# A change to a kernel

A Trainium2 kernel in raw Bass. Each change is traced through the code before it is run; then its result is given, and at the end why.

## The inputs

From the reference program:

~~~python
kernel_name = 'mk_xattn_seq_d2_seqx_r4_306c3e'
~~~

The reference program's inputs, by name, type and shape:

~~~text
x: float32 [128, 128, 256]
ctx_1024: float32 [128, 128, 256]
L0_xattn_ln1_g: float32 [256]
L0_xattn_ln1_b: float32 [256]
L0_xattn_sa_wq: float32 [256, 256]
L0_xattn_sa_bq: float32 [256]
L0_xattn_sa_wk: float32 [256, 256]
L0_xattn_sa_bk: float32 [256]
L0_xattn_sa_wv: float32 [256, 256]
L0_xattn_sa_bv: float32 [256]
L0_xattn_sa_wo: float32 [256, 256]
L0_xattn_sa_bo: float32 [256]
L0_xattn_ln2_g: float32 [256]
L0_xattn_ln2_b: float32 [256]
L0_xattn_ca_wq: float32 [256, 256]
L0_xattn_ca_bq: float32 [256]
L0_xattn_ca_wk: float32 [256, 256]
L0_xattn_ca_bk: float32 [256]
L0_xattn_ca_wv: float32 [256, 256]
L0_xattn_ca_bv: float32 [256]
L0_xattn_ca_wo: float32 [256, 256]
L0_xattn_ca_bo: float32 [256]
L0_xattn_ln3_g: float32 [256]
L0_xattn_ln3_b: float32 [256]
L0_xattn_fc1_w: float32 [256, 1024]
L0_xattn_fc1_b: float32 [1024]
L0_xattn_fc2_w: float32 [1024, 256]
L0_xattn_fc2_b: float32 [256]
L1_xattn_trans_W: float32 [512, 256]
L1_xattn_trans_b: float32 [256]
~~~

## The kernel

This version passes the check below. Parts that the changes do not touch are left out, as marked.

~~~python
from contextlib import ExitStack
import numpy as np
import concourse.bass as bass
from concourse import mybir
F32 = mybir.dt.float32
F32R = mybir.dt.float32r
BF16 = mybir.dt.bfloat16
ALU = mybir.AluOpType
ACT = mybir.ActivationFunctionType
AX_X = mybir.AxisListType.X
P = 128
TILES = 128
E = 256
KC = E // P
H = 16
HD = E // H
FF = 1024
FC = FF // P
G = 4
# ... lines 20 to 26 stand in the diff
    ctx = ExitStack()
    with ctx:
        def sb(name, shape, dt=F32):
            return ctx.enter_context(nc.sbuf_tensor(name, shape, dt))
# ... lines 31 to 46 left out
        w_hi = {k: sb(f"w_{k}_hi", [P, *v], F32R) for k, v in wshapes.items()}
        w_lo = {k: sb(f"w_{k}_lo", [P, *v], F32R) for k, v in wshapes.items()}
# ... lines 49 to 53 left out
        bias_ckv = sb("bias_ckv", [P, 2 * E])
        bias_cq = sb("bias_cq", [P, E])
# ... lines 56 to 61 left out
        c_in = [rows_in[:, U + i, :] for i in range(U)]
        xt_hi = sb("xt_hi", [P, KC, P], F32R)
        xt_lo = sb("xt_lo", [P, KC, P], F32R)
        ct_hi = [sb(f"ct_hi{i}", [P, KC, P], F32R) for i in range(U)]
        ct_lo = [sb(f"ct_lo{i}", [P, KC, P], F32R) for i in range(U)]
        cw = [sb(f"cw{i}", [P, E]) for i in range(U)]
# ... lines 68 to 71 left out
        kct_hi = sb("kct_hi", [P, G, P], F32R)
        kct_lo = sb("kct_lo", [P, G, P], F32R)
        skt_hi = sb("skt_hi", [P, G, P], F32R)
# ... lines 75 to 83 stand in the diff
        kcd = sb("kcd", [P, H, 2, HD])
        x2t_hi = sb("x2t_hi", [P, KC, P], F32R)
        x2t_lo = sb("x2t_lo", [P, KC, P], F32R)
        h3t_hi = sb("h3t_hi", [P, KC, M * P], F32R)
        h3t_lo = sb("h3t_lo", [P, KC, M * P], F32R)
# ... lines 89 to 91 left out
        x3 = sb("x3", [P, E])
# ... lines 93 to 102 left out
        qs = {c: sb(f"qs_{c}", [P, H, 2, HD], F32R) for c in "sc"}
        qt = dict.fromkeys("sc", sb("qt", [P, G, G, P], F32R))
        nm = {c: sb(f"nm_{c}", [P, G, 32], F32R) for c in "sc"}
        mdiag = dict.fromkeys("sc", sb("mdiag", [P, G, P], F32R))
# ... lines 107 to 113 stand in the diff
        at_lo = dict.fromkeys("sc", sb("at_lo", [P, KC, P], F32R))
        mask_f, mask_tf = osb["s"][:, 0, :], osb["s"][:, 1, :]
        xres = {"s": [sb(f"xres_s{i}", [P, E]) for i in range(2)], "c": [sb("xres_c", [P, E])] * 2}
        x1 = sb("x1", [P, E])
        x2 = sb("x2", [P, E])
        xhat = [sb("xhat0", [P, E])] + [sb("xhat1", [P, E])] * 2
        bst = [sb(f"bst{n}", [P, 6]) for n in range(3)]
        bmv = [sb(f"bmv{n}", [P, 2]) for n in range(3)]
# ... lines 122 to 128 stand in the diff
        st_scaled, st_split, st_cst, st_bmm, st_setup = sem("st_scaled"), sem("st_split"), sem("st_cst"), sem("st_bmm"), sem("st_setup")
        st_ones = sem("st_ones")
        st_hi, st_badd = sem("st_hi"), sem("st_badd")
# ... lines 132 to 138 stand in the diff
                 "fatt", "trfa", "fatt_t", "fy", "fpre", "ftan", "fout", "x2b")
        s = {n: sem("s_" + n) for n in names}
        per_chain = ("qs_hi", "qs_lo", "trq", "qt", "sc", "nm", "trm", "mdiag", "sct", "exp", "pv", "osb", "tro",
                     "rinv", "att", "tra", "at_hi", "at_lo", "y", "x", "xres")
        sc_ = {c: {n: sem(f"s_{c}_{n}") for n in per_chain} for c in "sc"}
        ln_s = [{n: sem(f"s_ln{k}_{n}") for n in ("st", "mv", "var", "rstd", "xhat")} for k in range(3)]
        BIAS_BANKS = [A0, A1, B0, C0, sc[:, 0, :]]
        F1_BANKS = [C0, B0, A0, A1]
        def tile_of(dram, index):
            if isinstance(index, int):
# ... lines 149 to 155 stand in the diff
        def lds(at):
            return 16 * (at[0] + at[1] // U + 1)
        wjobs = [("sqk", "L0_xattn_sa_wq", 0, 0.25, 0, E), ("sqk", "L0_xattn_sa_wk", 0, 1.0, E, E),
                 ("sv", "L0_xattn_sa_wv", 0, 1.0, 0, E), ("so", "L0_xattn_sa_wo", None, 1.0, 0, E),
# ... lines 160 to 171 left out
        def live(at):
            return not isinstance(at[0], int) or 0 <= U * at[0] + at[1] < TILES
        def steps(eng, slot):
            for u in range(U):
                slot(0, u)
            with eng.Fori(1, TILES // U - 1) as i:
                for u in range(U):
                    slot(i, u)
# ... lines 180 to 190 stand in the diff
            def row(dst, name):
                sp.dma_start(dst, d[name].partition_broadcast(P)).then_inc(ld_cst, 16)
            for dst, src in ((ident[:, :], d["c_ident"]), (rope_c[:, :], d["c_rope_c"]), (rope_s[:, :], d["c_rope_s"]),
                             (mask_f, d["c_mask"]), (mask_tf, d["c_mask_t"]), (dmask[:, :], d["c_dmask"])):
                sp.dma_start(dst, src).then_inc(ld_cst, 16)
# ... lines 196 to 208 left out
            for j in range(len(wjobs)):
                if j >= 2:
                    sp.wait_ge(st_split, j - 1)
                    if j - 2 in LN_JOBS:
                        sp.wait_ge(st_bmm, LN_JOBS.index(j - 2) + 1)
# ... lines 214 to 218 left out
                sp.dma_start(wview(j)[0], src_ap.rearrange("(k p) n -> p k n", p=P)).then_inc(ld_w[j % 2], 16)
            def load(at):
                if not live(at):
                    return
                r = at[1] % U
                src = at[0] * U + at[1]
# ... lines 225 to 240 stand in the diff
                sp.wait_ge(q, 16 * TILES // 2)
        @block.tensor
        def _(pe):
            pe.wait_ge(st_cst, 1)
            for m, j in enumerate(LN_JOBS):
                pe.wait_ge(ld_w[j % 2], 16 * (j // 2 + 1))
                raw, ln = wview(j)[0], wjobs[j][2]
                if wjobs[j][0] == "f1":
                    for c in range(FC):
                        for k in range(KC):
                            mm = pe.matmul(BIAS_BANKS[m][:, c:c + 1], raw[:, k, c * P:(c + 1) * P], ln_b[:, ln, k:k + 1],
                                           start=(k == 0), stop=(k == KC - 1))
                else:
                    for k in range(KC):
                        mm = pe.matmul(BIAS_BANKS[m][:, 0:E], ln_brep[:, ln, k, :], raw[:, k, :],
                                       start=(k == 0), stop=(k == KC - 1))
                mm.then_inc(st_bmm, 1)
            pe.wait_ge(st_setup, 1)
            def transposes(out, src, count):
                for k in range(count):
                    t = pe.transpose(out[:, k * P:(k + 1) * P], src[:, k * P:(k + 1) * P], ident[:, :])
                return t
            def split3(out, a_hi, a_lo, b_hi, b_lo, k, first, last):
# ... lines 264 to 304 stand in the diff
                mm.then_inc(s["kvc"], 1)
            def trq(c, at):
                pe.wait_ge(sc_[c]["qs_hi"], n(at))
# ... lines 308 to 324 stand in the diff
            def causal_mask(mask):
                for b in range(G):
                    pe.matmul(sc[:, b, :].rearrange("p (g k) -> p g k", g=G), ident_bf[:, :],
                              mask[:, :].unsqueeze(1).broadcast_to([P, G, P]), start=True, stop=False,
                              skip_group_check=True)
            def scores(c, at):
                kh = keys_of(c, at)[0]
# ... lines 332 to 340 stand in the diff
                    for b in range(G):
                        mm = pe.matmul(sc[:, g, b * P:(b + 1) * P], qt[c][:, g, b, :], kh[:, g, :],
                                       start=(b == 0 and c == "c"), stop=(b == G - 1), skip_group_check=True)
                    mm.then_inc(sc_[c]["sc"], 1)
            def trm(c, at):
                pe.wait_ge(sc_[c]["nm"], n(at))
# ... lines 347 to 362 stand in the diff
                              stop=False, skip_group_check=True)
                for g in range(G):
                    for kk in (kh, kl):
                        mm = pe.matmul(sc[:, g, :], kk[:, g, :], qt[c][:, g, :, :].rearrange("p b q -> p (b q)"),
                                       start=False, stop=(kk is kl), skip_group_check=True)
# ... lines 368 to 377 stand in the diff
                    for b in range(G):
                        mm = pe.matmul(bank_of[c]["pv"][32 * b:32 * b + 32, g * P:(g + 1) * P],
                                       vaug[c][at[1] % 2][:, G * g + b, :], pt[c][:, g, b, :], start=True, stop=True,
                                       skip_group_check=True)
# ... lines 382 to 387 stand in the diff
                transposes(bank_of[c]["a"], att[c][:, :, :].rearrange("p h e -> p (h e)"), KC)\
                    .then_inc(sc_[c]["tra"], 1)
            def y(c, at):
# ... lines 391 to 393 left out
                for k in range(KC):
                    mm = split3(bank_of[c]["y"][:, 0:E], at_hi[c][:, k, :], at_lo[c][:, k, :], w_hi[w][:, k, :],
                                w_lo[w][:, k, :], k, k == 0, k == KC - 1)
                mm.then_inc(sc_[c]["y"], 1)
            def trx2(at):
                pe.wait_ge(ln_s[1]["xhat"], n(at))
                transposes(B0, xhat[1][:, :], KC).then_inc(s["trx2"], 1)
            def qc(at):
                pe.wait_ge(s["x2t_hi"], n(at))
                pe.wait_ge(s["x2t_lo"], n(at))
                for k in range(KC):
                    mm = split3(B0[:, 0:E], x2t_hi[:, k, :], x2t_lo[:, k, :], w_hi["cq"][:, k, :],
                                w_lo["cq"][:, k, :], k, k == 0, k == KC - 1)
                mm.then_inc(s["qc"], 1)
            def trx3(at):
# ... lines 409 to 424 stand in the diff
                                    w_lo["f1"][:, kk, c * P:(c + 1) * P], h3t_hi[:, kk, :], h3t_lo[:, kk, :],
                                    kk, kk == 0, kk == KC - 1)
                    if c % 2:
                        mm.then_inc(s["f1"], 1)
            def f2(at):
                j = at[1] % M
                gd = 2 * at[0] + at[1] // M + 1
                pe.wait_ge(s["hid_hi"], FP * gd)
                pe.wait_ge(s["hid_lo"], FP * gd)
                need(pe, s["fpre"], n(at, 0))
                for c in range(FC):
                    mm = split3(C0[:, 0:E], hid_hi[:, c, j * P:(j + 1) * P], hid_lo[:, c, j * P:(j + 1) * P],
                                w_hi["f2"][:, c, :], w_lo["f2"][:, c, :], c, c == 0, c == FC - 1)
                mm.then_inc(s["f2"], 1)
            def trf(at):
                pe.wait_ge(s["x3"], n(at))
                transposes(C0, x3[:, :], KC).then_inc(s["trf"], 1)
            def fs(at):
# ... lines 443 to 445 left out
                for k in range(KC):
                    mm = split3(C0[:, 0:P], x3t_hi[:, k, :], x3t_lo[:, k, :], ch[:, k, :], cl[:, k, :],
                                k, k == 0, k == KC - 1)
                mm.then_inc(s["fs"], 1)
# ... lines 450 to 452 left out
            def fy(at):
                pe.wait_ge(s["fatt_t"], n(at))
                pe.wait_ge(s["cw"], n(at))
                pe.matmul(C0[:, 0:E], fatt_t[:, :], cw[at[1] % U][:, :], start=True, stop=False, skip_group_check=True)
                for k in range(KC):
                    mm = split3(C0[:, 0:E], x3t_hi[:, k, :], x3t_lo[:, k, :], w_hi["t1"][:, k, :],
# ... lines 459 to 496 stand in the diff
        def _(dve):
            def sub(out, a, hi, signal):
                dve.tensor_tensor(out, a, hi.bitcast(F32), ALU.subtract).then_inc(signal, 1)
# ... lines 500 to 537 left out
            def layernorm(k, src, at):
# ... lines 539 to 544 left out
                dve.tensor_scalar(xhat[k][:, :], src, bmv[k][:, 0:1], rstd[k][:, 0:1], ALU.subtract, ALU.mult)\
                    .then_inc(q["xhat"], 1)
            def ln1(at):
                if not live(at):
                    return
# ... lines 550 to 561 stand in the diff
                v = src.rearrange("p (h s e) -> p h s e", s=2, e=HD // 2)
                o = out2.rearrange("p (h s e) -> p h s e", s=2, e=HD // 2)
                nh = width // HD
                for half in range(2):
                    w = dve.tensor_tensor(o[:, :, half, :], v[:, :, 1 - half, :],
# ... lines 567 to 574 stand in the diff
                need(dve, rsin_used, count)
                rotate(rsin[:, 0:width], t[:, :], sig_b, width)
                dve.wait_ge(sig_b, n(at))
                dve.wait_ge(sig_a, n(at))
# ... lines 579 to 585 stand in the diff
                need(dve, sc_["c"]["pv"], n(at, -1))
                dve.wait_ge(s["kvc"], n(at))
                dve.tensor_tensor(vaug["c"][at[1] % 2][:, :, 0:HD], A1[:, E:2 * E].rearrange("p (h e) -> p h e", e=HD),
                                  bias_ckv[:, E:2 * E].rearrange("p (h e) -> p h e", e=HD), ALU.add)\
                    .then_inc(s["v_c"], 1)
            def qs_lo(c, at):
                dve.wait_ge(sc_[c]["qs_hi"], n(at))
                src = (qkf[:, 0:E] if c == "s" else qcf[:, :]).rearrange("p (h e) -> p h e", e=HD)
                sub(qs[c][:, :, 1, :], src, qs[c][:, :, 0, :], sc_[c]["qs_lo"])
            def skt_lo_(at):
                dve.wait_ge(s["skt_hi"], n(at))
                sub(skt_lo[:, :, :], A1[:, :].rearrange("p (k q) -> p k q", q=P), skt_hi[:, :, :], s["skt_lo"])
            def kct_lo_(at):
                dve.wait_ge(s["kct_hi"], n(at))
                sub(kct_lo[:, :, :], A0[:, :].rearrange("p (k q) -> p k q", q=P), kct_hi[:, :, :], s["kct_lo"])
            def maxima(c, at):
                for half in (slice(0, 2), slice(2, 4)):
                    dve.wait_ge(sc_[c]["sc"], G * n(at, 0) + half.stop)
                    w = dve.tensor_reduce(nm[c][:, half, 0:G], sc[:, half, :].rearrange("p g (b k) -> p g b k", b=G),
                                          AX_X, ALU.max, negate=True)
                w.then_inc(sc_[c]["nm"], 1)
            def mdiag_(c, at):
                dve.wait_ge(sc_[c]["trm"], n(at))
                dve.tensor_tensor(mdiag[c][:, :, :], bank_of[c]["m"][:, 0:P].unsqueeze(1).broadcast_to([P, G, P]),
                                  dmask[:, :].unsqueeze(2).broadcast_to([P, G, P]), ALU.mult)\
                    .then_inc(sc_[c]["mdiag"], 1)
# ... lines 612 to 619 left out
            def at_lo_(c, at):
                dve.wait_ge(sc_[c]["at_hi"], n(at))
                sub(at_lo[c][:, :, :], bank_of[c]["a"][:, 0:E].rearrange("p (k q) -> p k q", k=KC), at_hi[c][:, :, :],
                    sc_[c]["at_lo"])
# ... lines 624 to 633 left out
            def x2t_lo_(at):
                dve.wait_ge(s["x2t_hi"], n(at))
                sub(x2t_lo[:, :, :], B0[:, 0:E].rearrange("p (k q) -> p k q", k=KC), x2t_hi[:, :, :], s["x2t_lo"])
            def h3t_lo_(at):
                j = at[1] % M
                dve.wait_ge(s["h3t_hi"], n(at))
                sub(h3t_lo[:, :, j * P:(j + 1) * P], B0[:, 0:E].rearrange("p (k q) -> p k q", k=KC),
                    h3t_hi[:, :, j * P:(j + 1) * P], s["h3t_lo"])
            def hid_lo_(i, u):
# ... lines 643 to 645 left out
                for c in range(FP):
                    dve.wait_ge(s["hid_hi"], FP * (gd - 1) + c + 1)
                    sub(hid_lo[:, 2 * c:2 * c + 2, :], hid[c % 2][:, :, :], hid_hi[:, 2 * c:2 * c + 2, :], s["hid_lo"])
            def x3_(at):
                dve.wait_ge(s["f2"], n(at))
                dve.wait_ge(s["x2b"], n(at))
                need(dve, s["fout"], n(at, 0))
                dve.tensor_tensor(x3[:, :], C0[:, 0:E], x2b[at[1] % U][:, :], ALU.add).then_inc(s["x3"], 1)
            def x3t_lo_(at):
                dve.wait_ge(s["x3t_hi"], n(at))
                sub(x3t_lo[:, :, :], C0[:, 0:E].rearrange("p (k q) -> p k q", k=KC), x3t_hi[:, :, :], s["x3t_lo"])
            def fmax_(at):
                dve.wait_ge(s["fs"], n(at))
                dve.tensor_reduce(fmax[:, :], C0[:, 0:P], AX_X, ALU.max, negate=True).then_inc(s["fmax"], 1)
            def fatt_(at):
                dve.wait_ge(s["fexp"], n(at))
                dve.reciprocal(frec[:, :], fsum[:, :]).then_inc(s["frec"], 1)
                dve.wait_ge(s["frec"], n(at))
                dve.tensor_scalar(fatt[:, :], fexp[:, :], frec[:, 0:1], None, ALU.mult).then_inc(s["fatt"], 1)
            def fpre_(at):
                dve.wait_ge(s["fy"], n(at))
# ... lines 667 to 705 stand in the diff
        @block.scalar
        def _(act):
# ... lines 708 to 720 stand in the diff
                src = (qkf[:, 0:E] if c == "s" else qcf[:, :]).rearrange("p (h e) -> p h e", e=HD)
                copy(qs[c][:, :, 0, :], src, sc_[c]["qs_hi"])
            def twice(dst, src, at, ready, used, signal):
                act.wait_ge(ready, n(at))
                need(act, used, n(at, 0))
                v = src.rearrange("p (h e) -> p h e", e=HD).unsqueeze(2).broadcast_to([P, H, 2, HD])
                copy(dst[:, :, :, :], v, signal)
# ... lines 728 to 736 stand in the diff
                w.then_inc(sc_[c]["qt"], 1)
            def skt_hi_(at):
                act.wait_ge(s["trk"], n(at))
                need(act, sc_["s"]["sct"], G * n(at, 0))
                copy(skt_hi[:, :, :], A1[:, :].rearrange("p (k q) -> p k q", q=P), s["skt_hi"])
            def kct_hi_(at):
                act.wait_ge(s["trkc"], n(at))
# ... lines 744 to 757 stand in the diff
                       .then_inc(sc_[c]["exp"], 1)
            def osb_(c, at):
                act.wait_ge(sc_[c]["pv"], n(at))
                copy(osb[c][:, :, :].rearrange("p g q -> p (g q)"), bank_of[c]["pv"][:, :], sc_[c]["osb"])
            def at_hi_(c, at):
                act.wait_ge(sc_[c]["tra"], n(at))
                copy(at_hi[c][:, :, :], bank_of[c]["a"][:, 0:E].rearrange("p (k q) -> p k q", k=KC), sc_[c]["at_hi"])
            def x2t_hi_(at):
                act.wait_ge(s["trx2"], n(at))
                copy(x2t_hi[:, :, :], B0[:, 0:E].rearrange("p (k q) -> p k q", k=KC), s["x2t_hi"])
            def h3t_hi_(at):
                j = at[1] % M
                act.wait_ge(s["trx3"], n(at))
                if j == 0:
                    need(act, s["f1"], FP * (2 * at[0] + at[1] // M))
                copy(h3t_hi[:, :, j * P:(j + 1) * P], B0[:, 0:E].rearrange("p (k q) -> p k q", k=KC), s["h3t_hi"])
            def gelus(i, u):
                gd = group(i, u)
                if gd is None:
                    return
                for c in range(FC):
# ... lines 779 to 781 left out
                    act.activation(hid[c // 2 % 2][:, c % 2, :], F1_BANKS[c // 2][:, c % 2 * M * P:(c % 2 + 1) * M * P],
                                   ACT.Gelu_apprx_tanh, bias=bias_f1[:, c:c + 1]).then_inc(s["gelu"], 1)
            def x3t_hi_(at):
                act.wait_ge(s["trf"], n(at))
                copy(x3t_hi[:, :, :], C0[:, 0:E].rearrange("p (k q) -> p k q", k=KC), s["x3t_hi"])
            def fexp_(at):
                act.wait_ge(s["fmax"], n(at))
                act.activation(fexp[:, :], C0[:, 0:P], ACT.Exp, bias=fmax[:, 0:1], accum_out=fsum[:, :])\
                   .then_inc(s["fexp"], 1)
            def fatt_t_(at):
                act.wait_ge(s["trfa"], n(at))
                copy(fatt_t[:, :], C0[:, 0:P], s["fatt_t"])
            def ftan_(at):
# ... lines 795 to 824 stand in the diff
        def _(pool):
            pool.wait_ge(st_setup, 1)
            def cosines(at, out, t, width, ready, signal, used, used2):
                pool.wait_ge(ready, n(at))
# ... lines 829 to 832 left out
                pool.tensor_tensor(out[:, :].rearrange("p (h e) -> p h e", e=HD),
                                   t[:, :].rearrange("p (h e) -> p h e", e=HD),
                                   rope_c[:, :].unsqueeze(1).broadcast_to([P, nh, HD]), ALU.mult).then_inc(signal, 1)
            def rstd_(k, at):
# ... lines 837 to 843 left out
            def xres_s(at):
                if not live(at):
                    return
                pool.wait_ge(ld_x[at[1] % U], lds(at))
# ... lines 848 to 850 left out
            def xres_c(at):
                pool.wait_ge(sc_["s"]["x"], n(at))
                need(pool, sc_["c"]["x"], n(at, 0))
                pool.tensor_tensor(xres["c"][at[1] % 2][:, :], x1[:, :], bias_co[:, :], ALU.add)\
# ... lines 855 to 861 stand in the diff
                if gd is None:
                    return
                need(pool, s["f2"], n((i, u - FUSE_LAG)))
                for c in range(FP):
                    pool.wait_ge(s["gelu"], FC * (gd - 1) + 2 * c + 2)
                    pool.tensor_tensor(hid_hi[:, 2 * c:2 * c + 2, :], hid[c % 2][:, :, :],
                                       ones_f[:, :].unsqueeze(1).broadcast_to([P, 2, M * P]), ALU.mult).then_inc(s["hid_hi"], 1)
            def fout_(at):
                pool.wait_ge(s["ftan"], n(at))
# ... lines 871 to 891 stand in the diff
    inv = (f(1.0) / f(10000.0) ** (np.arange(0, HD, 2, dtype=f) / f(HD))).astype(f)
# ... lines 893 to 914 left out
~~~

## The check

Each version is built for the chip and then run in the instruction-level simulator with its race detector on. The run must end, and the outputs must be finite and agree with the reference within bounds. A version can fail by a data race, a semaphore race, a deadlock, NaN or inf, wrong values, a read of memory that it has not written, or a refusal by the build. The simulator fills memory that was never written with NaN and refuses most reads of bytes that still belong to an earlier tile. The race detector takes semaphore waits and drains, with what follows from them, as order. Queue order serves between TensorE's matmuls and transposes, except in the row-tile case below; on another engine it does not order a compute instruction's write after an earlier compute instruction's read, whatever the distance. It also counts as data races, when nothing orders them, two engines on one PSUM bank and 32-partition quadrant, reads included; two matmuls from different row tiles of one tiling mode into one bank and quadrant; and two Pool instructions in which different Q7 cores both read or both write the same 16 partitions, the cores being counted from each operand's start partition. A wait on an engine's compute instruction covers its earlier compute instructions. Most reads of SBUF or PSUM bytes last written under another tensor's name are refused, padding included.

## Change 1, to the kernel above

~~~diff
--- before.py
+++ after.py
@@ -20,7 +20,7 @@
 M = 2
 FP = FC // 2
 U = 4
-FUSE_LAG = 3
+FUSE_LAG = 4
 EPS = 1e-5
 NEG = -3.0e38
 def build(nc, d, out_d):
@@ -75,9 +75,8 @@
         skt_lo = sb("skt_lo", [P, G, P], F32R)
         tqk = sb("tqk", [P, 2 * E])
         qkf = sb("qkf", [P, 2 * E])
-        tkc = sb("tkc", [P, E])
+        tkc = tqc = sb("tkc", [P, E])
         kcf = sb("kcf", [P, E])
-        tqc = sb("tqc", [P, E])
         qcf = sb("qcf", [P, E])
         rsin = sb("rsin", [P, 2 * E])
         kd = sb("kd", [P, H, 2, HD])
@@ -107,7 +106,7 @@
         pt = dict.fromkeys("sc", sb("pt", [P, G, G, P]))
         stage = [pt["s"][:, :, :, :].rearrange("p b g q -> p (b g q)"), rows_in[:, :, :].rearrange("p r n -> p (r n)")]
         ln_brep = x2b_all[:, 0:3 * KC * P].rearrange("p (l k n) -> p l k n", l=3, k=KC)
-        osb = dict.fromkeys("sc", sb("osb", [P, G, P]))
+        osb = {c: sb(f"osb_{c}", [P, G, P]) for c in "sc"}
         rinv = {c: sb(f"rinv_{c}", [P, H]) for c in "sc"}
         att = dict.fromkeys("sc", sb("att", [P, H, HD]))
         at_hi = dict.fromkeys("sc", sb("at_hi", [P, KC, P], F32R))
@@ -122,7 +121,7 @@
         rstd = [sb(f"rstd{n}", [P, 1]) for n in range(3)]
         sc = ctx.enter_context(nc.psum_tensor("sc", [P, G, 512], F32))
         A0, A1, B0, C0 = [ctx.enter_context(nc.psum_tensor(n, [P, 512], F32)) for n in ("A0", "A1", "B0", "C0")]
-        bank_of = {"s": {"q": A0, "m": A1, "pv": B0, "o": B0, "a": B0, "y": B0},
+        bank_of = {"s": {"q": A0, "m": A1, "pv": A1, "o": B0, "a": B0, "y": B0},
                    "c": {"q": B0, "m": B0, "pv": B0, "o": B0, "a": B0, "y": B0}}
         ld_w = [sem(f"ld_w{i}") for i in range(2)]
         ld_cst = sem("ld_cst")
@@ -132,7 +131,7 @@
         ld_x = [sem(f"ld_x{i}") for i in range(G)]
         ld_c = [sem(f"ld_c{i}") for i in range(G)]
         st_o = [sem(f"st_o{i}") for i in range(2)]
-        names = ("trx", "xt_hi", "xt_lo", "xc_hi", "xc_lo", "qk", "kvc", "vcw", "tqk", "r1", "r2", "qkf", "tkc", "r1k", "r2k", "kcf",
+        names = ("trx", "trc", "vs", "xt_hi", "xt_lo", "xc_hi", "xc_lo", "qk", "kvc", "vcw", "tqk", "r1", "r2", "qkf", "tkc", "r1k", "r2k", "kcf",
                  "v_s", "v_c", "cw", "kd", "kcd", "trk", "skt_hi", "skt_lo", "trkc", "kct_hi", "kct_lo",
                  "trx2", "x2t_hi", "x2t_lo", "qc", "tqc", "r1q", "r2q", "qcf", "trx3", "h3t_hi", "h3t_lo",
                  "f1", "gelu", "hid_hi", "hid_lo", "f2", "x3", "trf", "x3t_hi", "x3t_lo", "fs", "fmax", "fexp", "frec",
@@ -149,7 +148,8 @@
                 return dram[index]
             return dram[bass.ds(index, 1), :, :].rearrange("a p n -> p (a n)")
         def n(at, k=1):
-            return U * at[0] + at[1] + k
+            count = U * at[0] + at[1] + k
+            return min(count, TILES) if isinstance(count, int) else count
         def need(eng, sm, count):
             if not isinstance(count, int) or count > 0:
                 eng.wait_ge(sm, count)
@@ -180,11 +180,11 @@
             for u in range(U + FUSE_LAG):
                 slot(TILES // U - 1 + u // U, u % U)
         def tiles(i, u):
-            return (i, u), (i, u - 1), (i, u - FUSE_LAG)
+            return (i, u), (i, u - 1), (i, u - 2), (i, u - FUSE_LAG)
         def group(i, u):
-            return 2 * i + u // M if u % M == 0 and live((i, u - 1)) else None
+            return 2 * i + u // M if u % M == 1 and live((i, u - 2)) else None
         def before(i, u):
-            return 2 * i + (u - 1) // M
+            return 2 * i + u // M - 1
         block = ctx.enter_context(nc.Block())
         @block.sync
         def _(sp):
@@ -225,16 +225,16 @@
                 need(sp, ln_s[0]["xhat"], n(at, -3))
                 need(sp, sc_["s"]["xres"], n(at, -3))
                 sp.dma_start(x_in[r], tile_of(d["x"], src)).then_inc(ld_x[r], 16)
-                need(sp, s["trx"], n(at, -3))
+                need(sp, s["trc"], n(at, -3))
                 sp.dma_start(c_in[r], tile_of(d["ctx_1024"], src)).then_inc(ld_c[r], 16)
             def slot(i, u):
-                load((i, u + 3))
-                f = tiles(i, u)[2]
+                load((i, u + 2))
+                f = tiles(i, u)[3]
                 if live(f):
                     sp.wait_ge(s["fout"], n(f))
                     sp.dma_start(tile_of(out_d, f[0] * U + f[1]), o_out[f[1] % 2][:, :]).then_inc(st_o[f[1] % 2], 16)
             sp.wait_ge(st_setup, 1)
-            for u in range(3):
+            for u in range(2):
                 load((0, u))
             steps(sp, slot)
             for q in st_o:
@@ -264,41 +264,48 @@
                 pe.matmul(out, a_hi, b_hi, start=first, stop=False, skip_group_check=True)
                 pe.matmul(out, a_hi, b_lo, start=False, stop=False, skip_group_check=True)
                 return pe.matmul(out, a_lo, b_hi, start=False, stop=last, skip_group_check=True)
-            def trx(at):
-                u = at[1]
-                pe.wait_ge(ln_s[0]["xhat"], n(at))
-                pe.wait_ge(ld_c[u % U], lds(at))
+            def trc(at):
+                v = at[1] + 1
+                pe.wait_ge(ld_c[at[1] % U], lds(at))
                 need(pe, s["kct_hi"], n(at, 0))
                 need(pe, s["kct_lo"], n(at, 0))
-                if u % M == 1:
-                    need(pe, s["gelu"], FC * before(*at))
-                transposes(A0[:, 0:E], xhat[0][:, :], KC)
-                transposes(A0[:, E:2 * E], c_in[u % U], KC).then_inc(s["trx"], 1)
+                if v % M == 0:
+                    need(pe, s["gelu"], FC * before(at[0], v))
+                transposes(A0[:, E:2 * E], c_in[at[1] % U], KC).then_inc(s["trc"], 1)
+            def trx(at):
+                pe.wait_ge(ln_s[0]["xhat"], n(at))
+                transposes(A0[:, 0:E], xhat[0][:, :], KC).then_inc(s["trx"], 1)
             def qk(at):
                 u = at[1]
                 pe.wait_ge(s["xt_hi"], n(at))
                 pe.wait_ge(s["xt_lo"], n(at))
                 need(pe, sc_["s"]["mdiag"], n(at, 0))
-                if u % M == 1:
-                    need(pe, s["gelu"], FC * before(*at))
+                need(pe, s["skt_hi"], n(at, 0))
+                need(pe, s["skt_lo"], n(at, 0))
                 for k in range(KC):
                     mm = split3(A1[:, :], xt_hi[:, k, :], xt_lo[:, k, :], w_hi["sqk"][:, k, :],
                                 w_lo["sqk"][:, k, :], k, k == 0, k == KC - 1)
                 mm.then_inc(s["qk"], 1)
-            def vcw(at):
+            def vs(at):
+                need(pe, s["xc_hi"], n(at, 0))
+                need(pe, s["xc_lo"], n(at, 0))
+                pe.wait_ge(s["xt_hi"], n(at))
+                pe.wait_ge(s["xt_lo"], n(at))
+                for k in range(KC):
+                    mm = split3(A0[:, 0:E], xt_hi[:, k, :], xt_lo[:, k, :], w_hi["sv"][:, k, :], w_lo["sv"][:, k, :],
+                                k, k == 0, False)
+                mm.then_inc(s["vs"], 1)
+            def vcw(at, alone):
                 ch, cl = ct_hi[at[1] % U], ct_lo[at[1] % U]
                 pe.wait_ge(s["xc_hi"], n(at))
                 pe.wait_ge(s["xc_lo"], n(at))
                 for k in range(KC):
-                    split3(A0[:, 0:E], xt_hi[:, k, :], xt_lo[:, k, :], w_hi["sv"][:, k, :], w_lo["sv"][:, k, :],
-                           k, k == 0, False)
-                for k in range(KC):
                     mm = split3(A0[:, E:2 * E], ch[:, k, :], cl[:, k, :], w_hi["t2"][:, k, :],
-                                w_lo["t2"][:, k, :], k, False, k == KC - 1)
+                                w_lo["t2"][:, k, :], k, alone and k == 0, k == KC - 1)
                 mm.then_inc(s["vcw"], 1)
             def kvc(at):
                 ch, cl = ct_hi[at[1] % U], ct_lo[at[1] % U]
-                pe.wait_ge(s["tqk"], n(at))
+                pe.wait_ge(sc_["s"]["osb"], n(at))
                 for k in range(KC):
                     mm = split3(A1[:, :], ch[:, k, :], cl[:, k, :], w_hi["ckv"][:, k, :],
                                 w_lo["ckv"][:, k, :], k, k == 0, k == KC - 1)
@@ -308,17 +315,19 @@
                 pe.wait_ge(sc_[c]["qs_lo"], n(at))
                 if c == "s":
                     pe.wait_ge(s["v_s"], n(at))
-                    pe.wait_ge(s["cw"], n(at))
+                    need(pe, s["cw"], n(at, 0))
                 flat = qs[c][:, :, :, :].rearrange("p h s e -> p (h s e)").bitcast(F32)
                 transposes(bank_of[c]["q"], flat, G).then_inc(sc_[c]["trq"], 1)
             def trk(at):
                 pe.wait_ge(s["kd"], n(at))
-                pe.wait_ge(s["tkc"], n(at))
-                pe.wait_ge(s["v_c"], n(at))
+                pe.wait_ge(s["tqk"], n(at))
+                need(pe, s["tkc"], n(at, 0))
+                need(pe, s["v_c"], n(at, 0))
                 transposes(A1, kd[:, :, :, :].rearrange("p h s e -> p (h s e)"), G).then_inc(s["trk"], 1)
             def trkc(at):
                 pe.wait_ge(s["kcd"], n(at))
-                pe.wait_ge(sc_["s"]["qt"], n(at))
+                pe.wait_ge(sc_["s"]["qt"], n(at, 2))
+                pe.wait_ge(s["cw"], n(at))
                 transposes(A0, kcd[:, :, :, :].rearrange("p h s e -> p (h s e)"), G).then_inc(s["trkc"], 1)
             def keys_of(c, at):
                 return (skt_hi, skt_lo) if c == "s" else (kct_hi, kct_lo)
@@ -332,9 +341,9 @@
                 pe.wait_ge(sc_[c]["qt"], n(at))
                 pe.wait_ge(s["skt_hi" if c == "s" else "kct_hi"], n(at))
                 if c == "s":
-                    need(pe, sc_["c"]["exp"], G * n(at, 0))
+                    need(pe, sc_["c"]["exp"], G * n(at, -1))
                 else:
-                    pe.wait_ge(sc_["s"]["exp"], G * n(at))
+                    pe.wait_ge(sc_["s"]["exp"], G * n(at, 2))
                 if c == "s":
                     causal_mask(mask_bf)
                 for g in range(G):
@@ -347,16 +356,18 @@
                 if c == "s":
                     pe.wait_ge(s["skt_hi"], n(at))
                     pe.wait_ge(s["skt_lo"], n(at))
+                    if (at[1] + 1) % M == 0:
+                        need(pe, s["gelu"], FC * before(at[0], at[1] + 1))
                 else:
                     pe.wait_ge(sc_["c"]["qt"], n(at))
                 pe.transpose(bank_of[c]["m"][:, 0:P], nm[c][:, :, :].rearrange("p b g -> p (b g)").bitcast(F32),
                              ident[:, :]).then_inc(sc_[c]["trm"], 1)
             def scores_t(c, at):
                 kh, kl = keys_of(c, at)
-                pe.wait_ge(sc_[c]["mdiag"], n(at))
                 pe.wait_ge(s["skt_lo" if c == "s" else "kct_lo"], n(at))
                 if c == "s":
                     causal_mask(mask_t_bf)
+                pe.wait_ge(sc_[c]["mdiag"], n(at))
                 for g in range(G):
                     pe.matmul(sc[:, g, :], ones_r[32 * g:32 * g + 32, :],
                               mdiag[c][32 * g:32 * g + 32, :, :].rearrange("p b q -> p (b q)"), start=(c == "c"),
@@ -368,10 +379,7 @@
                     mm.then_inc(sc_[c]["sct"], 1)
             def pv(c, at):
                 if c == "s":
-                    need(pe, s["h3t_hi"], n(at, 0))
-                    need(pe, s["h3t_lo"], n(at, 0))
-                    if at[1] % M == 0:
-                        need(pe, s["gelu"], FC * (2 * at[0] + at[1] // M))
+                    pe.wait_ge(s["tqk"], n(at, 2))
                 pe.wait_ge(s["v_s" if c == "s" else "v_c"], n(at))
                 for g in range(G):
                     pe.wait_ge(sc_[c]["exp"], G * n(at, 0) + g + 1)
@@ -382,6 +390,11 @@
                 mm.then_inc(sc_[c]["pv"], 1)
             def tro(c, at):
                 pe.wait_ge(sc_[c]["osb"], n(at))
+                if c == "s":
+                    need(pe, s["h3t_hi"], n(at, 0))
+                    need(pe, s["h3t_lo"], n(at, 0))
+                    if at[1] % M == 0:
+                        need(pe, s["gelu"], FC * before(at[0], at[1] + 2))
                 transposes(bank_of[c]["o"], osb[c][:, :, :].rearrange("p g q -> p (g q)"), G).then_inc(sc_[c]["tro"], 1)
             def tra(c, at):
                 pe.wait_ge(sc_[c]["att"], n(at))
@@ -409,16 +422,16 @@
                 pe.wait_ge(ln_s[2]["xhat"], n(at))
                 transposes(B0, xhat[2][:, :], KC).then_inc(s["trx3"], 1)
             def f1(i, u):
-                gd, k, f = group(i, u), (i, u - 1), (i, u - FUSE_LAG)
+                gd, (a, k, m, f) = group(i, u), tiles(i, u)
                 if gd is None:
                     return
-                pe.wait_ge(s["h3t_hi"], n(k))
-                pe.wait_ge(s["h3t_lo"], n(k))
+                pe.wait_ge(s["h3t_hi"], n(m))
+                pe.wait_ge(s["h3t_lo"], n(m))
                 need(pe, s["fpre"], n(f))
-                if live((i, u)):
-                    pe.wait_ge(s["kct_hi"], n((i, u)))
-                    pe.wait_ge(s["kct_lo"], n((i, u)))
-                    pe.wait_ge(sc_["s"]["mdiag"], n((i, u)))
+                for q in ("kct_hi", "kct_lo", "tkc", "v_c"):
+                    pe.wait_ge(s[q], n(k))
+                for q in ("skt_hi", "skt_lo"):
+                    pe.wait_ge(s[q], n(a))
                 for c in range(FC):
                     for kk in range(KC):
                         mm = split3(F1_BANKS[c // 2][:, c % 2 * M * P:(c % 2 + 1) * M * P], w_hi["f1"][:, kk, c * P:(c + 1) * P],
@@ -459,38 +472,40 @@
                                 w_lo["t1"][:, k, :], k, False, k == KC - 1)
                 mm.then_inc(s["fy"], 1)
             def slot(i, u):
-                a, k, f = tiles(i, u)
-                A, K, F = live(a), live(k), live(f)
+                a, k, m, f = tiles(i, u)
+                A, K, X, F = live(a), live(k), live(m), live(f)
+                if K: scores("s", k)
+                if X: tro("s", m)
+                if K: trc(k)
                 if A: trx(a)
+                if X: tra("s", m)
+                if K: trm("s", k)
+                if K: scores_t("s", k)
+                if X: y("s", m)
+                if A: qk(a)
+                if X: trx2(m)
+                if F: f2(f)
+                if X: qc(m)
                 if K: pv("s", k)
-                if A: qk(a)
-                if K: tro("s", k)
-                if A: vcw(a)
-                if K: tra("s", k)
-                if A: kvc(a)
-                if K: y("s", k)
-                if F: f2(f)
-                if K: trx2(k)
                 if F: trf(f)
-                if K: qc(k)
+                if A: vs(a)
+                if K: vcw(k, not A)
+                if X: trq("c", m)
+                if K: kvc(k)
+                if F: fs(f)
                 if A: trk(a)
-                if F: fs(f)
-                if K: trq("c", k)
-                if K: scores("c", k)
+                if X: scores("c", m)
                 if F: trfa(f)
+                if A: trq("s", a)
+                if X: trm("c", m)
                 if F: fy(f)
-                if A: trq("s", a)
-                if K: trm("c", k)
-                if K: scores_t("c", k)
-                if A: trkc(a)
-                if K: pv("c", k)
-                if A: scores("s", a)
-                if K: tro("c", k)
-                if K: tra("c", k)
-                if A: trm("s", a)
-                if K: y("c", k)
-                if A: scores_t("s", a)
-                if K: trx3(k)
+                if X: scores_t("c", m)
+                if X: pv("c", m)
+                if K: trkc(k)
+                if X: tro("c", m)
+                if X: tra("c", m)
+                if X: y("c", m)
+                if X: trx3(m)
                 f1(i, u)
             steps(pe, slot)
         @block.vector
@@ -550,12 +565,16 @@
                 dve.wait_ge(ld_x[at[1] % U], lds(at))
                 need(dve, s["trx"], n(at, 0))
                 layernorm(0, x_in[at[1] % U], at)
-            def xc_lo(at):
+            def xt_lo_(at):
+                dve.wait_ge(s["xt_hi"], n(at))
+                need(dve, s["xc_hi"], n(at, 0))
+                need(dve, s["vs"], n(at, 0))
+                sub(xt_lo[:, :, :], A0[:, 0:E].rearrange("p (k q) -> p k q", q=P), xt_hi[:, :, :], s["xt_lo"])
+            def ct_lo_(at):
                 u = at[1]
                 dve.wait_ge(s["xc_hi"], n(at))
+                dve.wait_ge(s["xt_hi"], n(at, 2))
                 need(dve, s["fs"], n(at, -3))
-                need(dve, s["vcw"], n(at, 0))
-                sub(xt_lo[:, :, :], A0[:, 0:E].rearrange("p (k q) -> p k q", q=P), xt_hi[:, :, :], s["xt_lo"])
                 sub(ct_lo[u % U][:, :, :], A0[:, E:2 * E].rearrange("p (k q) -> p k q", q=P), ct_hi[u % U][:, :, :],
                     s["xc_lo"])
             def rotate(out2, src, sig, width):
@@ -567,8 +586,10 @@
                                           rope_s[:, half * 8:half * 8 + 8].unsqueeze(1).broadcast_to([P, nh, 8]),
                                           ALU.mult)
                 w.then_inc(sig, 1)
-            def bias_add(at, out, bank, bias, ready, signal):
+            def bias_add(at, out, bank, bias, ready, signal, used=(), count=0):
                 dve.wait_ge(ready, n(at))
+                for q in used:
+                    need(dve, q, count)
                 dve.tensor_tensor(out, bank, bias, ALU.add).then_inc(signal, 1)
             def rope(at, t, out, width, sig_t, sig_a, sig_b, sig_o, rsin_used, count):
                 dve.wait_ge(sig_t, n(at))
@@ -579,7 +600,8 @@
                 dve.tensor_tensor(out[:, :], out[:, :], rsin[:, 0:width], ALU.add).then_inc(sig_o, 1)
             def v_s(at):
                 need(dve, sc_["s"]["pv"], n(at, 0))
-                dve.wait_ge(s["vcw"], n(at))
+                dve.wait_ge(s["vs"], n(at))
+                need(dve, s["vcw"], n(at, 0))
                 dve.tensor_tensor(vaug["s"][at[1] % 2][:, :, 0:HD], A0[:, 0:E].rearrange("p (h e) -> p h e", e=HD),
                                   bias_sv[:, :].rearrange("p (h e) -> p h e", e=HD), ALU.add).then_inc(s["v_s"], 1)
             def v_c(at):
@@ -667,39 +689,40 @@
                 need(dve, s["fout"], n(at, 0))
                 dve.tensor_tensor(fpre[:, :], C0[:, 0:E], bias_t[:, :], ALU.add).then_inc(s["fpre"], 1)
             def slot(i, u):
-                a, k, f = tiles(i, u)
-                A, K, F = live(a), live(k), live(f)
-                if A: xc_lo(a)
+                a, k, m, f = tiles(i, u)
+                A, K, X, F = live(a), live(k), live(m), live(f)
+                if K: maxima("s", k)
+                if X: normalise("s", m)
+                if A: xt_lo_(a)
+                if K: ct_lo_(k)
+                if K: mdiag_("s", k)
+                if X: at_lo_("s", m)
+                if X: residual("s", m)
                 if A: bias_add(a, tqk[:, :], A1[:, :], bias_sqk[:, :], s["qk"], s["tqk"])
-                if K: normalise("s", k)
-                if A: rope(a, tqk, qkf, 2 * E, s["tqk"], s["r1"], s["r2"], s["qkf"], s["qcf"], n(a, -1))
+                if X: x2t_lo_(m)
+                if A: rope(a, tqk, qkf, 2 * E, s["tqk"], s["r1"], s["r2"], s["qkf"], s["kcf"], n(a, -1))
+                if F: x3_(f)
+                if X: bias_add(m, tqc[:, :], B0[:, 0:E], bias_cq[:, :], s["qc"], s["tqc"], (s["r1k"], s["r2k"]), n(m))
+                if X: rope(m, tqc, qcf, E, s["tqc"], s["r1q"], s["r2q"], s["qcf"], s["qkf"], n(m, 3))
+                if X: qs_lo("c", m)
                 if A: v_s(a)
-                if K: at_lo_("s", k)
                 if A: qs_lo("s", a)
-                if A: bias_add(a, tkc[:, :], A1[:, 0:E], bias_ckv[:, 0:E], s["kvc"], s["tkc"])
-                if K: residual("s", k)
-                if A: v_c(a)
-                if A: rope(a, tkc, kcf, E, s["tkc"], s["r1k"], s["r2k"], s["kcf"], s["qkf"], n(a))
-                if F: x3_(f)
-                if K: x2t_lo_(k)
-                if K: bias_add(k, tqc[:, :], B0[:, 0:E], bias_cq[:, :], s["qc"], s["tqc"])
-                if K: rope(k, tqc, qcf, E, s["tqc"], s["r1q"], s["r2q"], s["qcf"], s["kcf"], n(a) if A else n(k))
-                if K: qs_lo("c", k)
+                if F: x3t_lo_(f)
+                if K: bias_add(k, tkc[:, :], A1[:, 0:E], bias_ckv[:, 0:E], s["kvc"], s["tkc"], (s["r1q"], s["r2q"]), n(k, 0))
+                if K: v_c(k)
+                if K: rope(k, tkc, kcf, E, s["tkc"], s["r1k"], s["r2k"], s["kcf"], s["qcf"], n(k, 0))
+                if F: fmax_(f)
+                if F: fatt_(f)
+                if X: maxima("c", m)
                 if A: skt_lo_(a)
-                if F: x3t_lo_(f)
-                if F: fmax_(f)
-                if K: maxima("c", k)
-                if F: fatt_(f)
-                if K: mdiag_("c", k)
+                if X: mdiag_("c", m)
                 if F: fpre_(f)
-                if A: kct_lo_(a)
-                if A: maxima("s", a)
-                if K: normalise("c", k)
-                if K: at_lo_("c", k)
-                if A: mdiag_("s", a)
-                if K: residual("c", k)
                 ln1((i, u + 1))
-                if K: h3t_lo_(k)
+                if X: normalise("c", m)
+                if X: at_lo_("c", m)
+                if K: kct_lo_(k)
+                if X: residual("c", m)
+                if X: h3t_lo_(m)
                 hid_lo_(i, u)
             ln1((0, 0))
             steps(dve, slot)
@@ -708,13 +731,16 @@
             act.wait_ge(st_setup, 1)
             def copy(out, src, signal):
                 act.copy(out, src).then_inc(signal, 1)
-            def xc_hi(at):
-                u = at[1]
+            def xt_hi_(at):
+                act.wait_ge(s["trx"], n(at))
+                need(act, s["trc"], n(at, 0))
+                need(act, s["vs"], n(at, 0))
+                copy(xt_hi[:, :, :], A0[:, 0:E].rearrange("p (k q) -> p k q", q=P), s["xt_hi"])
+            def ct_hi_(at):
+                act.wait_ge(s["trc"], n(at))
+                act.wait_ge(s["trx"], n(at, 2))
                 need(act, s["fs"], n(at, -3))
-                act.wait_ge(s["trx"], n(at))
-                need(act, s["vcw"], n(at, 0))
-                copy(xt_hi[:, :, :], A0[:, 0:E].rearrange("p (k q) -> p k q", q=P), s["xt_hi"])
-                copy(ct_hi[u % U][:, :, :], A0[:, E:2 * E].rearrange("p (k q) -> p k q", q=P), s["xc_hi"])
+                copy(ct_hi[at[1] % U][:, :, :], A0[:, E:2 * E].rearrange("p (k q) -> p k q", q=P), s["xc_hi"])
             def qs_hi(c, at):
                 act.wait_ge(s["qkf" if c == "s" else "qcf"], n(at))
                 need(act, sc_[c]["trq"], n(at, 0))
@@ -728,9 +754,9 @@
             def qt_(c, at):
                 act.wait_ge(sc_[c]["trq"], n(at))
                 if c == "s":
-                    need(act, sc_["c"]["sct"], G * n(at, 0))
+                    need(act, sc_["c"]["sct"], G * n(at, -1))
                 else:
-                    act.wait_ge(sc_["s"]["sct"], G * n(at))
+                    act.wait_ge(sc_["s"]["sct"], G * n(at, 2))
                 for b in range(G):
                     part = slice(32 * b, 32 * b + 32)
                     w = act.copy(qt[c][part, :, b, :], bank_of[c]["q"][part, :].rearrange("p (g q) -> p g q", q=P))
@@ -744,14 +770,15 @@
                 need(act, sc_["c"]["sct"], G * n(at, 0))
                 copy(kct_hi[:, :, :], A0[:, :].rearrange("p (k q) -> p k q", q=P), s["kct_hi"])
             def cw_(at):
-                act.wait_ge(s["v_s"], n(at))
+                act.wait_ge(s["vcw"], n(at))
+                act.wait_ge(s["v_s"], n(at, 2))
                 need(act, s["fy"], n(at, -3))
                 copy(cw[at[1] % U][:, :], A0[:, E:2 * E], s["cw"])
             def exps(c, at):
                 if c == "s":
-                    need(act, sc_["c"]["pv"], n(at, 0))
+                    need(act, sc_["c"]["pv"], n(at, -1))
                 else:
-                    need(act, sc_["s"]["pv"], n(at))
+                    act.wait_ge(sc_["s"]["pv"], n(at, 2))
                 for g in range(G):
                     act.wait_ge(sc_[c]["sct"], G * n(at, 0) + g + 1)
                     act.activation(pt[c][:, g, :, :].rearrange("p b q -> p (b q)"), sc[:, g, :], ACT.Exp)\
@@ -795,30 +822,31 @@
                 act.wait_ge(s["fpre"], n(at))
                 act.activation(fpre[:, :], fpre[:, :], ACT.Tanh).then_inc(s["ftan"], 1)
             def slot(i, u):
-                a, k, f = tiles(i, u)
-                A, K, F = live(a), live(k), live(f)
-                if A: xc_hi(a)
+                a, k, m, f = tiles(i, u)
+                A, K, X, F = live(a), live(k), live(m), live(f)
+                if A: xt_hi_(a)
+                if K: ct_hi_(k)
+                if X: at_hi_("s", m)
+                if K: exps("s", k)
+                if X: x2t_hi_(m)
+                if X: qs_hi("c", m)
                 if K: osb_("s", k)
+                if F: x3t_hi_(f)
                 if A: qs_hi("s", a)
                 if A: twice(kd, qkf[:, E:2 * E], a, s["qkf"], s["trk"], s["kd"])
-                if A: cw_(a)
-                if K: at_hi_("s", k)
-                if A: twice(kcd, kcf[:, :], a, s["kcf"], s["trkc"], s["kcd"])
-                if K: x2t_hi_(k)
-                if F: x3t_hi_(f)
+                if X: qt_("c", m)
+                if K: cw_(k)
+                if F: fexp_(f)
                 if A: skt_hi_(a)
-                if K: qs_hi("c", k)
-                if K: qt_("c", k)
-                if F: fexp_(f)
+                if K: twice(kcd, kcf[:, :], k, s["kcf"], s["trkc"], s["kcd"])
                 if F: fatt_t_(f)
-                if K: exps("c", k)
+                if X: exps("c", m)
+                if X: osb_("c", m)
                 if A: qt_("s", a)
-                if A: kct_hi_(a)
-                if K: osb_("c", k)
-                if K: at_hi_("c", k)
+                if K: kct_hi_(k)
+                if X: at_hi_("c", m)
                 if F: ftan_(f)
-                if A: exps("s", a)
-                if K: h3t_hi_(k)
+                if X: h3t_hi_(m)
                 gelus(i, u)
             steps(act, slot)
         @block.gpsimd
@@ -855,7 +883,7 @@
                     .then_inc(sc_["c"]["xres"], 1)
             def x2b_(at):
                 pool.wait_ge(sc_["c"]["x"], n(at))
-                need(pool, s["x3"], n(at, -3))
+                need(pool, s["x3"], n(at, -1))
                 pool.tensor_tensor(x2b[at[1] % U][:, :], x2[:, :], bias_f2[:, :], ALU.add).then_inc(s["x2b"], 1)
             def hid_hi_(i, u):
                 gd = group(i, u)
@@ -871,21 +899,20 @@
                 need(pool, st_o[at[1] % 2], 16 * (2 * at[0] + at[1] // 2))
                 pool.tensor_tensor(o_out[at[1] % 2][:, :], fpre[:, :], x3[:, :], ALU.add).then_inc(s["fout"], 1)
             def slot(i, u):
-                a, k, f = tiles(i, u)
-                A, K, F = live(a), live(k), live(f)
+                a, k, m, f = tiles(i, u)
+                A, K, X, F = live(a), live(k), live(m), live(f)
+                if X: rstd_(1, m)
+                if X: xres_c(m)
                 if A: cosines(a, qkf, tqk, 2 * E, s["tqk"], s["r1"], sc_["s"]["qs_lo"], s["kd"])
-                if K: rstd_(1, k)
-                if K: xres_c(k)
-                if A: cosines(a, kcf, tkc, E, s["tkc"], s["r1k"], s["kcd"], None)
-                if K: cosines(k, qcf, tqc, E, s["tqc"], s["r1q"], sc_["c"]["qs_lo"], None)
+                if X: cosines(m, qcf, tqc, E, s["tqc"], s["r1q"], sc_["c"]["qs_lo"], None)
+                if K: cosines(k, kcf, tkc, E, s["tkc"], s["r1k"], s["kcd"], None)
+                if K: xres_s(k)
+                rstd_(0, (i, u + 1))
                 if F: fout_(f)
-                if K: rstd_(2, k)
-                if K: x2b_(k)
-                rstd_(0, (i, u + 1))
-                xres_s((i, u + 1))
+                if X: rstd_(2, m)
+                if X: x2b_(m)
                 hid_hi_(i, u)
             rstd_(0, (0, 0))
-            xres_s((0, 0))
             steps(pool, slot)
 def shape_constants():
     f = np.float32
~~~

### Trace

1. Hunks in order.
- FUSE_LAG goes 3→4.
- `tqc` aliases `tkc`, and `osb` is split per chain.
- Self `pv` moves from B0 to A1; semaphores `trc` and `vs` are added.
- `n` is capped at 128 for ints. `tiles` yields a=u, k=u-1, m=u-2, f=u-4. `group` fires at odd u; `before` is changed.
- SP loads two tiles ahead.
- PE: `trx` is split into `trc`/`trx` and `vcw` into `vs`/`vcw`. `qk`, `kvc`, `trq`, `trk`, `trkc`, `scores`, `trm`, `pv`, `tro`, `f1` get new or changed waits, `scores_t` only moves its mdiag wait behind `causal_mask`, and the slot order is new.
- DVE, ACT and Pool: `xt`/`ct` copies are split, rope waits change, slots are reordered, and `x2b_` waits on `n(at,-1)`.

2. Group counts. Slot 3: gd = 0+3//2 = 1 and `live((0,1))`, so tiles 0,1. `f2` of tile 0 in slot 4 asks gd = 1. Slot 5 = (1,1): gd 2, tiles 2,3. Slot 129 = (32,1): gd 64, tiles 126,127, with `live` of 127 true. `before` at slot 4 = (1,0): 2-1 = 1, the slot-3 group. `trc` passes at[1]+1 = u, `tro` at[1]+2 = u, `trm` at[1]+1 = u; all even. In slot 2, `before` is 0 and `need` skips. `hid_hi_` in slot 5 waits f2 ≥ 2, so tile 1 has been read. h3t for tile 2 (slot 4) waits f1 ≥ 4, one group. Counts agree.

3. Tail and cap. Slot 128: a dead, k=127, m=126. `tqk` n(k,2) would be 129 and becomes 128; `sct`, `exp` and `pv` waits become 4*128 or 128. Slot 129's `f1` asks 128 of kct, tkc, v_c and skt. None is unreachable. The Fori ends at tile slot 123, where n(at,2) stays within 128.

4. A0. PE order: trc(k), trx(a), vs(a), vcw(k), trq s(a), trkc(k), f1. Can `trx` write while ACT reads the ctx half? `ct_hi_` waits `trx` n(at,2), so both writes are over. Can DVE and ACT meet? `xt_lo_` waits `xc_hi` n(at,0), tile k; `ct_lo_` waits xt_hi n(at,2). `vs` waits all four halves before writing. `v_s` waits `vcw` of k, `cw_` waits `v_s` of a, and `trq` s waits v_s and cw. `trkc` waits qt s n(at,2) and cw. Next `trc` waits kct_hi/kct_lo of k-1 and gelu. In slot 1 kct is skipped, but `scores("s",0)` ahead of it waited qt s 1, so the slot-0 reader is finished. Closed.

5. Accumulation in A0. `vcw` starts with `alone and k == 0`. With A live, `vs` has just issued start=True, clearing the bank's bits, and writes only columns 0..255; the first t2 matmul overwrites columns 256..511. In slot 128 `alone` is true and vcw clears them itself. Slot 0 has only `vs`. Values are right. Nothing before `vs` leaves bits that survive.

6. A1. Order: trm s(k), qk(a), pv s(k), kvc(k), trk(a), f1. `qk` waits mdiag s of k; `pv` waits tqk of a; `kvc` waits osb s of k; `trk` waits tkc and v_c of k; `f1` waits skt_hi/lo of a and tkc/v_c of k; next `trm` waits skt_hi/lo and gelu. Every reader has a wait.

7. B0 and C0. `tro("s",m)` waits h3t of m-1 and, on even slots, gelu. The chain tro, tra, y, trx2, qc, trq c, trm c, pv c, tro c, tra c, y c, trx3 follows data dependencies, and `f1` waits h3t of m. C0's `f2` waits fpre of the earlier tile and hid_hi, which implies all gelus of the group.

8. sc, qt, pt, mdiag. Order alternates s(k), c(m), s(k+1). `scores("c",m)` waits s exp 4*(m+2); `scores("s",k)` waits c exp through k-2. `qt_` and `exps` use the same pairs. Does the early `causal_mask(mask_t_bf)`, now ahead of the mdiag wait, overwrite sc under `maxima`? `trm("s",k)` sits directly before it on PE and waits nm of k, signalled by the last reduce. Closed. mdiag c is written after trm c, which waited qt c, which waited the s sct counts, so the row-tile reads are over.

9. Shared SBUF. `tqc` over `tkc`: bias_add for m waits r1k and r2k n(m), both readers of tkc(m); bias_add for k waits r1q/r2q n(k,0), tile m. rsin order a, m, k: kcf n(a,-1), qkf n(m,3), qcf n(k,0), each the preceding user. Slot 128 has no rope a: qkf 128 is older than kcf(126)'s read. Is that write unordered? In slot 127 DVE's `kct_lo_(126)` waits kct_hi, which follows trkc, kcd and kcf(126). Ordered. osb_s(k) waits pv s(k), behind tro s(m) on PE. att/at_hi/at_lo rewrites follow later PE signals: tro or tra of the next chain lies behind the reads.

10. Rings. ct[k%4] waits fs of k-4 and cw[k%4] waits fy of k-4; kct(k) waits c sct of m and skt(a) waits s sct of k. x2b asks x3 of m-2 = f, executed earlier in the same slot on DVE. Load t waits trc, xhat and xres of t-4, all by slot t-3. lds for tile (i,-1) gives 16i, its own load count. Residual internals are left out, but xres c(m+1), issued behind x2b(m) on Pool, precedes the next use.

11. Cycle search over one slot. DVE maxima s, normalise s, xt_lo need scores, tro, trx. PE y s needs at_lo; qk needs xt_lo; pv s needs exps and tqk. ACT x2t_hi and qs_hi c need trx2, qc and DVE rope m. DVE v_s needs vs and vcw, both ahead of trq c. kvc needs osb s, which ACT reaches after qs_hi c; nothing there needs kvc. trk needs DVE's tkc and v_c, before skt_lo. trq s needs cw, which needs v_s. trkc needs qt s, after osb c, after pv c; tro c follows. Pool's rstd_2 sits behind fout, whose ftan follows at_hi c and fpre, both ahead of residual c. rstd_0 for u+1 precedes fout, so ln1 does not stall. No cycle.

12. Space grows by 2 KiB for osb_c less 1 KiB for tqc, small. New operands are the old kinds on the same engines; GpSimd gets none in PSUM. osb_c is written by `osb_` before `tro` reads it.

13. No fault found. The riskiest access is the two-tile sharing of A0 between halves; `ct_hi_`'s wait on `trx` n(at,2) and `vs`'s waits on xc_hi/xc_lo close it. The forecast is a pass, with residual doubt over left-out waits.

Verdict before the run: it passes the check (chance of passing: 85 in 100).

### Result

The version passed the check.

## Why change 1 passed

A near version deadlocked:

~~~text
DeadlockException: Deadlock detected!
simulate(): machine quiescent with 16 timeline(s) still parked — deadlock:
  Core 0: ACT waits for PE, PE waits for DVE, DVE waits for PL, PL waits for ACT.
  The program has branches, so an instruction said to be still to come may never run.
  Core 0: ACT is stuck at I-6303 (TensorCopy, kernel.py:733): s_c_tra (
~~~

From that version to this one:

~~~diff
--- before.py
+++ after.py
@@ -908,6 +908,6 @@
                 if K: cosines(k, kcf, tkc, E, s["tkc"], s["r1k"], s["kcd"], None)
                 if K: xres_s(k)
+                rstd_(0, (i, u + 1))
                 if F: fout_(f)
-                rstd_(0, (i, u + 1))
                 if X: rstd_(2, m)
                 if X: x2b_(m)
~~~

The closest danger is Pool's queue order around `fout_(f)`. `fout_` waits `s["ftan"]`. On ACT `ftan_(f)` stands behind `at_hi_("c", m)`, which waits `sc_[c]["tra"]`. PE's `tra("c", m)` waits `sc_[c]["att"]`, which likely comes from DVE's `normalise("c", m)`, queued behind `ln1((i, u + 1))`. `ln1` needs the rstd that Pool's `rstd_(0, (i, u + 1))` supplies.

The passing version issues `rstd_(0, (i, u + 1))` before `if F: fout_(f)`, so Pool feeds `ln1` without first waiting for ACT's `ftan`.

The near version has those two lines swapped, and its message gives exactly this ring: ACT waits for PE (stuck at I-6303 on `s_c_tra`), PE for DVE, DVE for PL, PL for ACT. Only the ACT wait is named; the other three waits are likely those above.

The rule comes from the code and the message: each engine meets its waits in its written order, so a producer queued behind a wait that depends on it never runs.

`rstd_(2, m)` may stay behind `fout_`, because `ftan_` waits `fpre` and stands on ACT behind `at_hi_("c", m)` and the entries before it, and in the printed order DVE reaches what these need ahead of `residual("c", m)`.

The trace in hindsight. The forecast was right. Step 11 decided it: "rstd_0 for u+1 precedes fout, so ln1 does not stall" is the order whose reversal deadlocked. The step did not write out the ring through `ftan`, `tra` and `att`, though it placed `ftan` behind at_hi c.



The recounts hold: gd 1 in slot 3 and gd 64 in slot 129, last Fori slot 123, x2b waiting on x3 of m-2, rsin order a, m, k, and 2 KiB less 1 KiB of space. Steps 10 and 11 rested partly on left-out lines: the bodies of `residual`, `normalise`, `ln1`'s statistics and `rstd_`. The pass settles those doubts for the simulator only; a chip run is not run.

To carry over. When a software pipeline's slots are reordered, take each engine's long wait, here Pool's `fout_` on `ftan`, and check that nothing queued behind it feeds, through the other engines' queues, the event it waits for.
